# A change to a kernel

A Trainium2 kernel in Tile for eight cores. Each change is traced through the code before it is run; then its result is given, and at the end why.

## The inputs

From the reference program:

~~~python
kernel_name = 'mk_decoder_preln_d1_seqx_r4_e17f54'
~~~

The reference program's inputs, by name, type and shape, before any split over the cores:

~~~text
x: bfloat16 [4, 512, 512]
ctx_2048: bfloat16 [4, 512, 512]
L0_attn_wq: bfloat16 [512, 2048]
L0_attn_wk: bfloat16 [512, 512]
L0_attn_wv: bfloat16 [512, 512]
L0_attn_wo: bfloat16 [2048, 512]
L0_ffn_Wg: bfloat16 [512, 8]
L0_ffn_W1: bfloat16 [8, 512, 704]
L0_ffn_W3: bfloat16 [8, 512, 704]
L0_ffn_W2: bfloat16 [8, 704, 512]
L0_ffn_sw1: bfloat16 [512, 704]
L0_ffn_sw3: bfloat16 [512, 704]
L0_ffn_sw2: bfloat16 [704, 512]
~~~

## The kernel

This version passes the check below.

~~~python
import numpy as np
import ml_dtypes
import concourse.bass as bass
from concourse import mybir
from concourse.masks import make_identity
from concourse.replica_groups import get_cc_xor_peer_info
from concourse.libnrt import logical_to_physical_core_id, get_dma_mask_from_physical, CoreAddress
F32 = mybir.dt.float32
BF = mybir.dt.bfloat16
I32 = mybir.dt.int32
U32 = mybir.dt.uint32
AF = mybir.ActivationFunctionType
ALU = mybir.AluOpType
AX = mybir.AxisListType
POOL = mybir.EngineType.Pool
SPLIT = 2.0 ** 20
SUBN = 1.5 * 2.0 ** 14
GRP = [list(range(8))]
PAIR = [[0, 1], [2, 3], [4, 5], [6, 7]]
MT = [128, 128, 128, 128, 96, 96]
MO = [0, 128, 256, 384, 512, 608]
def input_shard_spec():
    b = ("core_a", "core_b")
    a = ("core_a", "core_b", "hbm")
    return {
        "x": (b, None, None),
        "ctx_2048": (b, None, None),
        "L0_attn_wq": (None, "hbm"),
        "L0_attn_wk": (None, "hbm"),
        "L0_attn_wv": (None, "hbm"),
        "L0_attn_wo": ("hbm", None),
        "L0_ffn_W1": (a, None, None),
        "L0_ffn_W3": (a, None, None),
        "L0_ffn_W2": (a, None, None),
    }
def _rope_table():
    pos = np.arange(512, dtype=np.float32)
    fr = (10000.0 ** (-np.arange(0, 64, 2, dtype=np.float32) / 64)).astype(np.float32)
    th = np.outer(fr, pos).astype(np.float32)
    cs = np.stack([np.cos(th), np.sin(th)], 1)
    return np.tile(cs, (4, 1, 1)).astype(ml_dtypes.bfloat16)
class _InOrder:
    def __init__(self, tc, eng):
        self.tc, self.eng, self.on = tc, eng, False
    def __getattr__(self, name):
        fn = getattr(self.eng, name)
        def call(*a, **k):
            ins = fn(*a, **k)
            return self.tc.keep_in_program_order(ins) if self.on else ins
        return call
def kernel(tc, ins, outs):
    nc = tc.nc
    G, SP = nc.gpsimd, nc.sync
    T, S, V = _InOrder(tc, nc.tensor), _InOrder(tc, nc.scalar), _InOrder(tc, nc.vector)
    pin = tc.keep_in_program_order
    pid = nc.partition_id(engines=[mybir.EngineType.DVE])
    par = pid % 2
    with (
        tc.sbuf_pool(name="cst", bufs=1) as cst,
        tc.sbuf_pool(name="big", bufs=1) as big,
        tc.sbuf_pool(name="wrk", bufs=2) as wrk,
        tc.sbuf_pool(name="sml", bufs=4) as sml,
        tc.psum_pool(name="psA", bufs=2) as psA,
        tc.psum_pool(name="psB", bufs=2) as psB,
        tc.psum_pool(name="psC", bufs=2) as psC,
        tc.tile_pool(name="drm", bufs=1, space=bass.MemoryType.DRAM) as drm,
    ):
        xt = big.tile([128, 4, 512], BF, name="xt")
        xsrc = ins["x"][0].rearrange("(n p) d -> p n d", p=128)
        for t in range(4):
            SP.dma_start(out=xt[:, t], in_=xsrc[:, t])
        wk = big.tile([128, 4, 256], BF, name="wk")
        SP.dma_start(out=wk[:], in_=ins["L0_attn_wk"].rearrange("(n p) d -> p n d", p=128))
        cs = cst.tile([128, 2, 512], BF, name="cs")
        SP.dma_start(out=cs[:], in_=nc.inline_tensor(_rope_table(), name="ropetab")[:])
        wq = big.tile([128, 4, 1024], BF, name="wq", tag="wqsel")
        wqs = ins["L0_attn_wq"].rearrange("(n p) d -> p n d", p=128)
        for t in range(4):
            SP.dma_start(out=wq[:, t], in_=wqs[:, t])
        wv = big.tile([128, 4, 256], BF, name="wv")
        SP.dma_start(out=wv[:], in_=ins["L0_attn_wv"].rearrange("(n p) d -> p n d", p=128))
        cx = big.tile([128, 4, 512], BF, name="cx")
        SP.dma_start(out=cx[:], in_=ins["ctx_2048"][0].rearrange("(n p) d -> p n d", p=128))
        wo = big.tile([128, 8, 512], BF, name="wo")
        SP.dma_start(out=wo[:], in_=ins["L0_attn_wo"].rearrange("(n p) d -> p n d", p=128))
        wg = cst.tile([128, 4, 16], BF, name="wg")
        SP.dma_start(out=wg[:, :, 0:8], in_=ins["L0_ffn_Wg"].rearrange("(n p) d -> p n d", p=128))
        def load_ffn(nm, a1, a3, a2):
            w1 = big.tile([128, 4, 704], BF, name=nm + "1")
            pin(SP.dma_start(out=w1[:], in_=a1.rearrange("(n p) d -> p n d", p=128)))
            w3 = big.tile([128, 4, 704], BF, name=nm + "3")
            pin(SP.dma_start(out=w3[:], in_=a3.rearrange("(n p) d -> p n d", p=128)))
            w2 = big.tile([128, 6, 512], BF, name=nm + "2")
            pin(SP.dma_start(out=w2[:, 0:4], in_=a2[0:512].rearrange("(n p) d -> p n d", p=128)))
            pin(SP.dma_start(out=w2[0:96, 4:6], in_=a2[512:704].rearrange("(n p) d -> p n d", p=96)))
            return w1, w3, w2
        ones = cst.tile([128, 512], BF, name="ones")
        V.memset(ones[:], 1.0)
        wrm = psC.tile([128, 512], F32, name="mm")
        for _ in range(17):
            T.matmul(wrm[:], lhsT=ones[:, 0:128], rhs=ones[:], start=True, stop=True)
        ident = cst.tile([128, 128], BF, name="ident")
        make_identity(nc, ident[:])
        vx = big.tile([128, 4, 4, 65], BF, name="vx")
        def rsqrt(y, var, n, eps=1e-5):
            vh = sml.tile([128, n], F32, name="vh%d" % n)
            V.tensor_scalar(vh[:], var, eps, 0.5, ALU.add, ALU.mult)
            V.tensor_scalar(y.bitcast(I32), vh[:].bitcast(I32), -0.5, float(0x5F3759DF - (1 << 22)), ALU.mult, ALU.add)
            for _ in range(2):
                t = sml.tile([128, n], F32, name="nt%d" % n)
                if n == 1:
                    V.scalar_tensor_tensor(t[:], y, vh[:], y, ALU.mult, ALU.mult)
                else:
                    V.tensor_tensor(t[:], y, y, ALU.mult)
                    V.tensor_tensor(t[:], t[:], vh[:], ALU.mult)
                V.scalar_tensor_tensor(y, t[:], 1.5, y, ALU.subtract, ALU.mult)
            return vh
        def ln_stats(src):
            st = sml.tile([128, 6], F32, name="st")
            V.bn_stats(st[:], src)
            mv = sml.tile([128, 2], F32, name="mv")
            V.bn_aggr(mv[:], st[:])
            return mv
        def transpose4(src, dst, both=True, pool=0):
            ps_, nm_ = ((psC, "mm"), (psB, "pv"), (psA, "big"))[pool]
            tp = ps_.tile([128, 4, 128], BF, name=nm_)
            for k in range(4):
                T.transpose(tp[:, k], src[:, k * 128:(k + 1) * 128], ident[:])
            if both == "act":
                S.copy(dst, tp[:])
            elif both:
                S.copy(dst[:, 0:2], tp[:, 0:2])
                V.tensor_copy(dst[:, 2:4], tp[:, 2:4])
            else:
                V.tensor_copy(dst, tp[:])
        def e4m3_round(q, d, a, b):
            V.scalar_tensor_tensor(d[:, a:b], q[:, a:b], SPLIT, q[:, a:b], ALU.mult, ALU.subtract)
            V.scalar_tensor_tensor(q[:, a:b], q[:, a:b], SPLIT, d[:, a:b], ALU.mult, ALU.subtract)
            V.tensor_scalar(q[:, a:b], q[:, a:b], SUBN, SUBN, ALU.add, ALU.subtract)
        eps = cst.tile([128, 1], F32, name="eps")
        V.memset(eps[:], 1e-5)
        junk = cst.tile([128, 2], F32, name="junk")
        S.activation(junk[:, 0:1], eps[:], AF.Sqrt)
        xnT = big.tile([128, 4, 512], BF, name="xnT", tag="xnh")
        mv4 = cst.tile([128, 4, 2], F32, name="mv4")
        for t in range(4):
            st = sml.tile([128, 6], F32, name="st")
            V.bn_stats(st[:], xt[:, t])
            V.bn_aggr(mv4[:, t], st[:])
        rs4 = cst.tile([128, 4], F32, name="rs4")
        S.activation(rs4[:], mv4[:, :, 1], AF.Sqrt, bias=eps[:])
        pin(S.activation(junk[:, 1:2], eps[:], AF.Exp))
        V.reciprocal(rs4[:], rs4[:])
        for t in range(4):
            xn = wrk.tile([128, 512], BF, name="xn", bufs=4)
            V.tensor_scalar(xn[:], xt[:, t], mv4[:, t, 0:1], rs4[:, t:t + 1], ALU.subtract, ALU.mult)
            tp = (psC, psB)[t // 2].tile([128, 4, 128], BF, name=("mm", "pv")[t // 2])
            for k in range(4):
                T.transpose(tp[:, k], xn[:, k * 128:(k + 1) * 128], ident[:])
            (S.copy, V.tensor_copy)[t // 2](xnT[:, :, t * 128:(t + 1) * 128], tp[:])
        def proj_rope(lhs, outA, outB):
            ps = psA.tile([128, 2, 512], F32, name="big")
            for hf in range(2):
                for k in range(4):
                    T.matmul(ps[:, hf], lhsT=lhs(k, hf), rhs=xnT[:, k], start=(k == 0), stop=(k == 3))
            ab = wrk.tile([128, 2, 512], BF, name="ab")
            S.copy(ab[:], ps[:])
            c = wrk.tile([128, 2, 512], BF, name="rc")
            s = wrk.tile([128, 2, 512], BF, name="rsn")
            V.tensor_mul(c[:], ab[:], cs[:, 0:1].to_broadcast([128, 2, 512]))
            V.tensor_mul(s[:], ab[:], cs[:, 1:2].to_broadcast([128, 2, 512]))
            V.tensor_sub(outA, c[:, 0], s[:, 1])
            V.tensor_add(outB, c[:, 1], s[:, 0])
        kAB = big.tile([128, 2, 512], BF, name="kAB", tag="kx")
        wkp = big.tile([128, 4, 2, 128], BF, name="wkp")
        wk5 = wk[:].rearrange("p k (g h d) -> p k g h d", g=4, h=2)
        for h in range(2):
            G.tensor_copy(wkp[:, :, h].rearrange("p k (g d) -> p k g d", g=4), wk5[:, :, :, h])
        identf = cst.tile([128, 128], F32, name="identf")
        iot8 = cst.tile([128, 8], F32, name="iot8")
        G.iota(iot8[:], pattern=[[1, 8]], base=0, channel_multiplier=0, allow_small_or_imprecise_dtypes=True)
        own1 = cst.tile([128, 1], F32, name="own1")
        V.tensor_copy(own1[:], iot8[:, bass.ds(par, 1)])
        own0 = cst.tile([128, 1], F32, name="own0")
        V.tensor_scalar(own0[:], own1[:], -1.0, 1.0, ALU.mult, ALU.add)
        V.tensor_copy(identf[:], ident[:])
        V.memset(wg[:, :, 8:9], 1.0 / 512.0)
        ca = cst.tile([128, 16], F32, name="ca")
        proj_rope(lambda k, hf: wkp[:, k, hf], kAB[:, 0], kAB[:, 1])
        qAB = big.tile([128, 2, 2, 4, 256], BF, name="qAB", tag="qx")
        wqp = big.tile([128, 4, 8, 128], BF, name="wqp", tag="wqx")
        for k in range(4):
            (V.tensor_copy if k == 3 else G.tensor_copy)(
                wqp[:, k].rearrange("p c (g d) -> p c g d", g=4), wq[:, k].rearrange("p (g c d) -> p c g d", g=4, c=8))
        def q_mm(half, jp, ps, parts):
            for jj, hf in parts:
                for k in range(4):
                    T.matmul(ps[:, jj, hf], lhsT=wqp[:, k, 4 * jp + 2 * jj + hf], rhs=xnT[:, k, 256 * half:256 * half + 256],
                             start=(k == 0), stop=(k == 3))
        def q_rope(half, jp, ps):
            tk = slice(256 * half, 256 * half + 256)
            ab = wrk.tile([128, 2, 2, 256], BF, name="ab")
            S.copy(ab[:], ps[:])
            c = wrk.tile([128, 2, 2, 256], BF, name="rc")
            s = wrk.tile([128, 2, 2, 256], BF, name="rsn")
            for z, dst in ((0, c), (1, s)):
                V.tensor_mul(dst[:].rearrange("p j h t -> p (j h) t"), ab[:].rearrange("p j h t -> p (j h) t"),
                             cs[:, z, tk].unsqueeze(1).to_broadcast([128, 4, 256]))
            V.tensor_sub(qAB[:, 0, half, 2 * jp:2 * jp + 2], c[:, :, 0], s[:, :, 1])
            V.tensor_add(qAB[:, 1, half, 2 * jp:2 * jp + 2], c[:, :, 1], s[:, :, 0])
        HALVES = ((0, 0), (0, 1), (1, 0), (1, 1))
        T.on = S.on = V.on = True
        for half, jp in ((0, 0), (0, 1), (1, 0), (1, 1)):
            qp = psA.tile([128, 2, 2, 256], F32, name="big")
            q_mm(half, jp, qp, HALVES)
            q_rope(half, jp, qp)
        G.memset(vx[:, :, :, 64:65], 1.0)
        def v_proj(t):
            if True:
                ps = psC.tile([128, 256], F32, name="mm")
                for k in range(4):
                    T.matmul(ps[:], lhsT=xnT[:, k, t * 128:(t + 1) * 128], rhs=wv[:, k], start=(k == 0), stop=(k == 3))
                S.copy(vx[:, t, :, 0:64], ps[:].rearrange("p (g d) -> p g d", g=4))
        pts, ob, oTs = {}, {}, {}
        QI = {1: 0, 3: 1, 0: 2, 2: 3}
        rcs = cst.tile([128, 4, 16], F32, name="rcs")
        KBS = {qb: [qb] + list(range(qb)) for qb in range(4)}
        def scores(qb, kb, gp, warm=0, wide=True):
            if gp == 0:
                pts[qb, kb] = wrk.tile([128, 4, 4, 128], BF, name="pt", bufs=8)
            qs = slice(qb % 2 * 128, qb % 2 * 128 + 128)
            sp = psA.tile([128, 2, 512], F32, name="big")
            for _ in range(warm):
                T.matmul(sp[:, 0], lhsT=ones[:, 0:128], rhs=ones[:], start=True, stop=True)
            for gl in range(2 if wide else 0):
                r = slice(64 * gl, 64 * gl + 64)
                T.matmul(sp[:, gl], lhsT=k2[r, gp, kb * 128:(kb + 1) * 128], rhs=q2[r, gp, qb // 2, :, qs],
                         start=True, stop=True, tile_position=(64 * gl, 0))
            for hf in range(0 if wide else 2):
                for g in (2 * gp, 2 * gp + 1):
                    r = slice(32 * g, 32 * g + 32)
                    T.matmul(sp[:, g % 2], lhsT=kAB[r, hf, kb * 128:(kb + 1) * 128],
                             rhs=qAB[r, hf, qb // 2, :, qs], start=(hf == 0), stop=(hf == 1),
                             tile_position=(32 * g, 0))
            sl = pts[qb, kb][:, 2 * gp:2 * gp + 2]
            S.activation(sl.rearrange("p a j q -> p (a j q)"), sp[:].rearrange("p a q -> p (a q)"), AF.Exp, scale=0.125)
            if kb == qb:
                s8 = sl.rearrange("p a j q -> p (a j) q")
                with tc.high_priority():
                    G.affine_select(out=s8, in_=s8, compare_op=ALU.is_ge, fill=0.0, base=0,
                                    pattern=[[0, 8], [1, 128]], channel_multiplier=-1)
        def attn_pv(qb, *gs):
            if 0 in gs:
                ob[qb] = wrk.tile([128, 16, 64], BF, name="o", bufs=2)
            for g in gs:
                pv = psB.tile([128, 4, 65], F32, name="pv")
                for j in range(4):
                    for kb in KBS[qb]:
                        T.matmul(pv[:, j], lhsT=pts[qb, kb][:, g, j], rhs=vx[:, kb, g], start=(kb == qb), stop=(kb == KBS[qb][-1]))
                rc = rcs[:, QI[qb], 4 * g:4 * g + 4]
                V.reciprocal(rc, pv[:, :, 64])
                V.tensor_tensor(ob[qb][:, 4 * g:4 * g + 4], pv[:, :, 0:64], rc.unsqueeze(2).to_broadcast([128, 4, 64]), ALU.mult)
        def attn_tr(qb, *hs, both=False, pool=0):
            if 0 in hs:
                oTs[qb] = wrk.tile([128, 8, 128], BF, name="oT")
            o2 = ob[qb][:].rearrange("p h d -> p (h d)")
            for h in hs:
                transpose4(o2[:, 512 * h:512 * h + 512], oTs[qb][:, 4 * h:4 * h + 4], both=both, pool=pool)
        wps = {}
        def attn_wo(qb, *cs_, add=True, alloc=True):
            if 0 in cs_ and alloc:
                wps[qb] = psC.tile([128, 512], F32, name="mm")
            for c in cs_:
                T.matmul(wps[qb][:], lhsT=oTs[qb][:, c], rhs=wo[:, c], start=(c == 0), stop=(c == 7))
            if 7 in cs_:
                attn_fin({3: 0, 1: 0, 2: 1, 0: 1}[qb], {3: 0, 2: 0, 1: 1, 0: 1}[qb], wps[qb], add)
        part = [big.tile([128, 2, 512], BF, name=f"part{i}") for i in range(2)]
        acc = [big.tile([128, 512], F32, name=f"acc{i}") for i in range(2)]
        def attn_fin(i, slot, ps, add=True):
            S.copy(part[i][:, slot], ps[:])
            if add:
                attn_acc(i, slot, ps)
        def attn_acc(i, slot, ps):
            own = (own1, own0)[slot]
            if slot == 1:
                xo = xt[:].rearrange("p a d -> p (a d)")[:, bass.ds((par * 2 + (1 - i)) * 512, 512)]
                V.scalar_tensor_tensor(acc[i][:], ps[:], own[:], xo, ALU.mult, ALU.add)
            else:
                V.scalar_tensor_tensor(acc[i][:], ps[:], own[:], acc[i][:], ALU.mult, ALU.add)
        recvs = [big.tile([128, 512], BF, name=f"recv{i}") for i in range(2)]
        def exchange(i):
            recv = recvs[i]
            with tc.collective(replica_groups=GRP, shared_outs=[recv[:]], sems=1, alternate_barrier_sems=True) as cc:
                (r,) = cc.sems
                for arm in tc.SwitchCoreId([POOL], n=512):
                    p = get_cc_xor_peer_info(arm.logical, 1, node_id_4=arm.node_id_4)
                    cc.remote_dma(recv[:], part[i][:, arm.logical % 2], remote_sem=r, pid=p.peer_pid,
                                  routing_id=p.peer_routing_id, dma_engine_mask=p.peer_dma_mask)
                cc.wait_inc(r, 16, acquire=[recv[:]])
        x2 = big.tile([128, 2, 512], F32, name="x2")
        x3 = [big.tile([128, 512], BF, name=f"x3_{i}") for i in range(2)]
        x3T = big.tile([128, 4, 256], BF, name="x3T")
        rs3 = cst.tile([128, 2], F32, name="rs3")
        l8 = cst.tile([128, 2, 8], F32, name="l8")
        m8 = cst.tile([128, 2, 8], F32, name="m8")
        oh = cst.tile([128, 2, 8], BF, name="oh")
        xall = [big.tile([128, 8, 512], BF, name=f"xall{i}", tag=("wqx", "qx")[i]) for i in range(2)]
        ohall = cst.tile([128, 8, 16], BF, name="ohall")
        hS = big.tile([128, 6, 256], BF, name="hS")
        s2 = [dict(), dict()]
        def std_of(var):
            sd = sml.tile([128, 1], F32, name="sd")
            S.activation(sd[:], var, AF.Sqrt, bias=eps[:])
            return sd
        def s2_x1(i):
            x1 = wrk.tile([128, 512], F32, name="x1")
            (G, V)[i].tensor_tensor(x1[:], acc[i][:], recvs[i][:], ALU.add)
            s2[i]["x1"] = x1
        def s2_stats(i):
            s2[i]["mv"] = ln_stats(s2[i]["x1"][:])
        def s2_center(i):
            x1, mv = s2[i]["x1"], s2[i]["mv"]
            if i:
                s2[i]["sd"] = std_of(mv[:, 1:2])
                s2_x1b(i)
            xc = wrk.tile([128, 512], F32, name="xc", tag="rsn")
            V.tensor_scalar(xc[:], x1[:], mv[:, 0:1], None, ALU.subtract)
            am = sml.tile([128, 4], F32, name="am")
            cl = sml.tile([128, 1], F32, name="cl")
            if i:
                V.tensor_scalar(cl[:], s2[i]["sd"][:], 1e-4, None, ALU.mult)
            V.tensor_reduce(am[:], xc[:].rearrange("p (b k) -> p b k", b=4), axis=AX.X, op=ALU.max,
                            apply_absolute_value=True)
            s2[i].update(xc=xc, am=am, cl=cl)
        def s2_scale(i):
            am, cl, mv = s2[i]["am"], s2[i]["cl"], s2[i]["mv"]
            rs = sml.tile([128, 1], F32, name="rs")
            if not i:
                vh = rsqrt(rs[:], mv[:, 1:2], 1)
                V.tensor_scalar(cl[:], vh[:], rs[:], 2e-4, ALU.mult, ALU.mult)
            ainv = sml.tile([128, 4], F32, name="ainv")
            V.tensor_scalar(ainv[:], am[:], cl[:], 1.0 / 448.0, ALU.max, ALU.mult)
            asc = sml.tile([128, 4], F32, name="asc")
            V.reciprocal(asc[:], ainv[:])
            dsc = sml.tile([128, 4], F32, name="dsc")
            if not i:
                V.tensor_scalar(dsc[:], ainv[:], rs[:], None, ALU.mult)
            s2[i].update(ainv=ainv, asc=asc, rs=rs, dsc=dsc, dq=wrk.tile([128, 4, 128], BF, name="adq", tag="o", bufs=2))
        def s2_mul(i, *bs):
            xc, asc = s2[i]["xc"], s2[i]["asc"]
            for b in bs:
                xb = xc[:, b * 128:(b + 1) * 128]
                V.tensor_scalar(xb, xb, asc[:, b:b + 1], None, ALU.mult)
        def s2_split(i, a, b):
            xc = s2[i]["xc"]
            c = wrk.tile([128, 512], F32, name="qc", tag="rc")
            d = wrk.tile([128, 512], F32, name="qd", tag="ab")
            V.tensor_scalar(c[:, a:b], xc[:, a:b], SPLIT + 1.0, None, ALU.mult)
            pin(G.tensor_tensor(d[:, a:b], c[:, a:b], xc[:, a:b], ALU.subtract))
            pin(G.tensor_tensor(xc[:, a:b], c[:, a:b], d[:, a:b], ALU.subtract))
        def s2_subn(i, a, b):
            xq = s2[i]["xc"][:, a:b]
            V.tensor_scalar(xq, xq, SUBN, SUBN, ALU.add, ALU.subtract)
        def s2_roundB():
            xc, asc = s2[1]["xc"], s2[1]["asc"]
            d = wrk.tile([128, 256], F32, name="qdl", tag="qdl", bufs=1)
            x4 = xc[:, 256:512].rearrange("p (b k) -> p b k", b=2)
            pin(G.tensor_tensor(x4, x4, asc[:, 2:4].unsqueeze(2).to_broadcast([128, 2, 128]), ALU.mult))
            s2_mul(1, 0, 1)
            s2_subn(0, 0, 512)
            s2_deq(0, 0, 1, 2, 3)
            s2_split(1, 256, 512)
            V.scalar_tensor_tensor(d[:], xc[:, 0:256], SPLIT, xc[:, 0:256], ALU.mult, ALU.subtract)
            V.scalar_tensor_tensor(xc[:, 0:256], xc[:, 0:256], SPLIT, d[:], ALU.mult, ALU.subtract)
            s2_subn(1, 0, 256)
            V.reciprocal(s2[1]["rs"][:], s2[1]["sd"][:])
            V.tensor_scalar(s2[1]["dsc"][:], s2[1]["ainv"][:], s2[1]["rs"][:], None, ALU.mult)
            s2_deq(1, 0, 1)
            s2_dT(0, both=False)
            s2_lg(0)
            s2_xattn(0, 0, 1)
            s2_subn(1, 256, 512)
            s2_deq(1, 2, 3)
        def s2_x1b(i):
            x1b = wrk.tile([128, 512], BF, name="x1b")
            S.copy(x1b[:], s2[i]["x1"][:])
            s2[i]["x1b"] = x1b
        def s2_deq(i, *bs):
            dq, xc, dsc = s2[i]["dq"], s2[i]["xc"], s2[i]["dsc"]
            for b in bs:
                xb = xc[:, b * 128:(b + 1) * 128]
                if b < 3 + (1 - i):
                    S.activation(dq[:, b], xb, AF.Copy, scale=dsc[:, b:b + 1])
                else:
                    V.tensor_scalar(dq[:, b], xb, dsc[:, b:b + 1], None, ALU.mult)
        def s2_x1T(i):
            x1T = wrk.tile([128, 4, 128], BF, name="x1T", tag="oT")
            transpose4(s2[i]["x1b"][:], x1T[:], both="act")
            s2[i]["x1T"] = x1T
        def s2_dT(i, both=True):
            dT = wrk.tile([128, 4, 128], BF, name="dT")
            transpose4(s2[i]["dq"][:].rearrange("p b k -> p (b k)"), dT[:], both=both)
            s2[i]["dT"] = dT
        def s2_lg(i):
            x1T, dT = s2[i]["x1T"], s2[i]["dT"]
            lg = psB.tile([128, 16], F32, name="pv")
            for k in range(4):
                T.matmul(lg[:, 0:9], lhsT=x1T[:, k], rhs=wg[:, k, 0:9], start=(k == 0), stop=False)
            for k in range(4):
                T.matmul(lg[:, 0:9], lhsT=dT[:, k], rhs=gw[:, k, 0:9], start=False, stop=(k == 3))
            s2[i]["lg"] = lg
        def s2_xattn(i, *ks):
            if 0 in ks:
                s2[i]["ps"] = psC.tile([128, 512], F32, name="mm")
            ps = s2[i]["ps"]
            for k in ks:
                T.matmul(ps[:], lhsT=s2[i]["dT"][:, k], rhs=wT[:, k], start=(k == 0), stop=(k == 3))
        def s2_gates():
            nm = sml.tile([128, 2], F32, name="nm2")
            i8 = sml.tile([128, 2, 8], U32, name="i8")
            ixf = sml.tile([128, 2], F32, name="ixf")
            L = [(1 - i, s2[i]["lg"]) for i in range(2)]
            for lt, lg in L:
                V.tensor_scalar(nm[:, lt:lt + 1], lg[:, 8:9], -1.0, None, ALU.mult)
            for lt, lg in L:
                V.scalar_tensor_tensor(l8[:, lt], cw[:], nm[:, lt:lt + 1], lg[:, 0:8], ALU.mult, ALU.add)
            for lt, lg in L:
                V.max(m8[:, lt], l8[:, lt])
            for lt, lg in L:
                V.max_index(i8[:, lt], m8[:, lt], l8[:, lt])
            V.tensor_copy(ixf[:], i8[:, :, 0])
            for lt, lg in L:
                V.tensor_scalar(oh[:, lt], iot8[:], ixf[:, lt:lt + 1], None, ALU.is_equal)
        def s2_x2(i):
            lt = 1 - i
            if i:
                xa = wrk.tile([128, 512], F32, name="xa", tag="ab")
                S.copy(xa[:], s2[i]["ps"][:])
                pin(G.tensor_tensor(x2[:, lt], s2[i]["x1"][:], xa[:], ALU.add))
            else:
                V.tensor_tensor(x2[:, lt], s2[i]["x1"][:], s2[i]["ps"][:], ALU.add)
        def s2_x3a(i):
            s2[i]["mv3"] = ln_stats(x2[:, 1 - i])
            s2[i]["sd3"] = std_of(s2[i]["mv3"][:, 1:2])
        def s2_x3b(i):
            lt, mv, sd = 1 - i, s2[i]["mv3"], s2[i]["sd3"]
            V.reciprocal(rs3[:, lt:lt + 1], sd[:])
            V.tensor_scalar(x3[lt][:], x2[:, lt], mv[:, 0:1], rs3[:, lt:lt + 1], ALU.subtract, ALU.mult)
        def warm(n, pool=0):
            wm = psB.tile([128, 1, 512], F32, name="pv") if pool else psA.tile([128, 2, 512], F32, name="big")
            for _ in range(n):
                T.matmul(wm[:, 0], lhsT=ones[:, 0:128], rhs=ones[:], start=True, stop=True)
        def s2_x3T(lt):
            transpose4(x3[lt][:], x3T[:, :, lt * 128:lt * 128 + 128], both="act")
        ustr = cst.tile([128, 128], BF, name="ustr")
        G.memset(ustr[:], 1.0)
        G.affine_select(out=ustr[:], in_=ustr[:], compare_op=ALU.is_gt, fill=0.0, base=0,
                        pattern=[[1, 128]], channel_multiplier=-1)
        em = cst.tile([128, 8], F32, name="em")
        V.tensor_reduce(em[:], identf[:].rearrange("p (t e) -> p e t", e=8), axis=AX.X, op=ALU.add)
        tpre = cst.tile([128, 16, 8], BF, name="tpre")
        V.tensor_copy(tpre[:], em[:].unsqueeze(1).to_broadcast([128, 16, 8]))
        G.affine_select(out=tpre[:], in_=tpre[:], compare_op=ALU.is_gt, fill=0.0, base=0,
                        pattern=[[8, 16], [0, 8]], channel_multiplier=-1)
        iot = cst.tile([128, 256], BF, name="iot")
        G.iota(iot[:], pattern=[[1, 256]], base=1, channel_multiplier=0, allow_small_or_imprecise_dtypes=True)
        GRPS = ((0, 4, 128), (4, 6, 96))
        def ffn_mm(w1, w3, rhs, cols, grp):
            m0, m1, w = GRPS[grp]
            pp = (psA.tile([128, 2, 4, 128], F32, name="big") if grp == 0 else
                  psB.tile([128, 2, 2, 128], F32, name="pv"))
            for a, ww in enumerate((w1, w3)):
                for m in range(m0, m1):
                    for k in range(4):
                        T.matmul(pp[0:w, a, m - m0], lhsT=ww[:, k, MO[m]:MO[m] + w], rhs=rhs[:, k, cols],
                                 start=(k == 0), stop=(k == 3))
            return pp
        def act_th(pp, grp):
            m0, m1, w = GRPS[grp]
            n = m1 - m0
            th = wrk.tile([128, 4, 128], F32, name="th", tag="ab")
            S.activation(th[0:w, 0:n], pp[0:w, 0, 0:n], AF.Tanh, scale=0.5)
            return th
        def act_u(th, pp, grp):
            m0, m1, w = GRPS[grp]
            n = m1 - m0
            u = wrk.tile([128, 4, 128], F32, name="sg", tag="rc")
            V.scalar_tensor_tensor(u[0:w, 0:n], th[0:w, 0:n], 1.0, pp[0:w, 0, 0:n], ALU.add, ALU.mult)
            return u
        def act_h(u, pp, hT, cols, grp):
            m0, m1, w = GRPS[grp]
            n = m1 - m0
            V.scalar_tensor_tensor(hT[0:w, m0:m1, cols], u[0:w, 0:n], 0.5, pp[0:w, 1, 0:n], ALU.mult, ALU.mult)
        def ffn_act(pp, hT, cols, grp):
            act_h(act_u(act_th(pp, grp), pp, grp), pp, hT, cols, grp)
        def ffn_up(w1, w3, rhs, hT, cols):
            for grp in range(2):
                ffn_act(ffn_mm(w1, w3, rhs, cols, grp), hT, cols, grp)
        def ffn_down(w2, hT, c):
            ps = psC.tile([128, 512], F32, name="mm")
            for m in range(6):
                T.matmul(ps[:], lhsT=hT[0:MT[m], m, c * 128:(c + 1) * 128], rhs=w2[0:MT[m], m], start=(m == 0), stop=(m == 5))
            return ps
        rt = {}
        def count():
            oha = ohall[:].rearrange("p r f -> p (r f)")
            ct = psB.tile([128, 128], F32, name="pv")
            T.matmul(ct[:], lhsT=oha, rhs=ones[:, 0:128], start=True, stop=True)
            cnt = cst.tile([128, 128], BF, name="cnt")
            S.copy(cnt[:], ct[:])
            pos = psB.tile([128, 16, 8], F32, name="pv")
            T.matmul(pos[:].rearrange("p t e -> p (t e)"), lhsT=ustr[:], rhs=oha, start=True, stop=False)
            T.matmul(pos[:].rearrange("p t e -> p (t e)"), lhsT=cnt[:], rhs=tpre[:].rearrange("p t e -> p (t e)"), start=False, stop=True)
            rt.update(pos=pos)
        def ranks():
            pos = rt["pos"]
            pm = cst.tile([128, 16], F32, name="pm")
            V.scalar_tensor_tensor(pm[:].unsqueeze(1), pos[:].rearrange("p t e -> p e t")[:, bass.ds(pid, 1)], 1.0,
                                   ohall[:].rearrange("p r (l e) -> p e (r l)", e=8)[:, bass.ds(pid, 1)], ALU.add, ALU.mult)
            po = cst.tile([128, 2, 8], F32, name="po")
            V.tensor_tensor(po[:].rearrange("p l e -> p (l e)"), pos[:].rearrange("p t e -> p (t e)")[:, bass.ds(pid * 16, 16)],
                            oh[:].rearrange("p l e -> p (l e)"), ALU.mult)
            rt.update(pm=pm, po=po)
        tokv = cst.tile([128, 16, 2], BF, name="tokv")
        G.iota(tokv[:, :, 0], pattern=[[0, 16]], base=0, channel_multiplier=1, allow_small_or_imprecise_dtypes=True)
        G.iota(tokv[:, :, 1].rearrange("p (r l) -> p r l", l=2), pattern=[[128, 8], [1024, 2]], base=0, channel_multiplier=0, allow_small_or_imprecise_dtypes=True)
        GMAX = 1e26
        flags = {}
        def guard_ne(i):
            rr = rcs[:, 2 * i:2 * i + 2].rearrange("p a h -> p (a h)")
            cl = sml.tile([128, 32], F32, name="gcl")
            V.tensor_scalar(cl[:], rr, 1.0 / GMAX, GMAX, ALU.max, ALU.min)
            ne = sml.tile([128, 32], BF, name="gne")
            V.tensor_tensor(ne[:], cl[:], rr, ALU.not_equal)
            return ne
        def guard_flag(i, ne):
            cn = psB.tile([1, 32], F32, name="pv")
            T.matmul(cn[:], lhsT=ones[:, 0:1], rhs=ne[:], start=True, stop=True)
            fl = sml.tile([1, 1], I32, name="gfl")
            V.tensor_reduce(fl[:], cn[:], axis=AX.X, op=ALU.max)
            flags[i] = fl
        def exact_softmax(i):
            rv = nc.values_load(flags[i][0:1, 0:1], min_val=0, max_val=128)
            on = T.on
            T.on = S.on = V.on = False
            with tc.If(rv != 0):
                if i:
                    V.tensor_copy(s2[0]["x1"][:, 0:1], s2[0]["x1"][:, 0:1])
                go = wrk.tile([128, 1280], BF, name="go", tag="pt", bufs=8)
                scs = [wrk.tile([128, 512], F32, name="gsc", tag="pt", bufs=8) for _ in range(2)]
                pps = [wrk.tile([128, 2, 512], BF, name="gp", tag="pt", bufs=8) for _ in range(2)]
                for qb in (1 - i, 3 - i):
                    nk = (qb + 1) * 128
                    ob[qb] = go[:, 0:1024].rearrange("p (h d) -> p h d", h=16)
                    qj = go[:, 1024:1280].rearrange("p (a q) -> p a q", a=2)
                    with tc.For_i(0, 4, 1) as j:
                        V.tensor_copy(qj.unsqueeze(2), qAB[:, :, qb // 2, bass.ds(j, 1), qb % 2 * 128:qb % 2 * 128 + 128])
                        for g in range(4):
                            r = slice(32 * g, 32 * g + 32)
                            sp = psA.tile([128, 512], F32, name="big")
                            for hf in range(2):
                                T.matmul(sp[:, 0:nk], lhsT=qj[r, hf],
                                         rhs=kAB[r, hf, 0:nk], start=(hf == 0), stop=(hf == 1), tile_position=(32 * g, 0))
                            sc, pp = scs[g % 2], pps[g % 2]
                            S.copy(sc[:, 0:nk], sp[:, 0:nk])
                            G.affine_select(out=sc[:, nk - 128:nk], in_=sc[:, nk - 128:nk], compare_op=ALU.is_ge,
                                            fill=-3e38, base=0, pattern=[[-1, 128]], channel_multiplier=1)
                            mx = sml.tile([128, 1], F32, name="gmx")
                            V.tensor_reduce(mx[:], sc[:, 0:nk], axis=AX.X, op=ALU.max)
                            V.tensor_scalar(mx[:], mx[:], -0.125, None, ALU.mult)
                            p, pT = pp[:, 0], pp[:, 1].rearrange("p (k q) -> p k q", k=4)
                            S.activation(p[:, 0:nk], sc[:, 0:nk], AF.Exp, bias=mx[:], scale=0.125)
                            tp = psA.tile([128, 4, 128], BF, name="big")
                            for kb in range(qb + 1):
                                T.transpose(tp[:, kb], p[:, kb * 128:(kb + 1) * 128], ident[:])
                            V.tensor_copy(pT[:, 0:qb + 1], tp[:, 0:qb + 1])
                            pv = psB.tile([128, 65], F32, name="pv")
                            for kb in range(qb + 1):
                                T.matmul(pv[:], lhsT=pT[:, kb], rhs=vx[:, kb, g], start=(kb == 0), stop=(kb == qb))
                            rc = sml.tile([128, 1], F32, name="grc")
                            V.reciprocal(rc[:], pv[:, 64:65])
                            V.tensor_scalar(ob[qb][:, bass.ds(j + 4 * g, 1)].rearrange("p a d -> p (a d)"), pv[:, 0:64], rc[:], None, ALU.mult)
                    attn_tr(qb, 0, 1)
                    attn_wo(qb, *range(8), add=(qb < 2), alloc=(qb < 2))
            T.on = S.on = V.on = on
        V.tensor_reduce(ca[:], cx[:].rearrange("p n (b k) -> p (n b) k", b=4), axis=AX.X, op=ALU.max,
                        apply_absolute_value=True)
        scores(1, 1, 0, wide=False)
        v_proj(0)
        k2 = big.tile([128, 2, 512], BF, name="k2")
        q2 = big.tile([128, 2, 2, 4, 256], BF, name="q2")
        def widen(dst, src):
            for gp in range(2):
                for hf in range(2):
                    pin(SP.dma_start(out=dst[:, gp].rearrange("(a h) t -> h a t", h=2)[hf],
                                     in_=src[64 * gp:64 * gp + 64, hf]))
        q2f, qABf = q2[:].rearrange("p g b j t -> p g (b j t)"), qAB[:].rearrange("p h b j t -> p h (b j t)")
        widen(k2[:], kAB[:])
        for ts in (slice(0, 1024), slice(1024, 1536), slice(1536, 2048)):
            widen(q2f[:, :, ts], qABf[:, :, ts])
        sw = load_ffn("sw", ins["L0_ffn_sw1"], ins["L0_ffn_sw3"], ins["L0_ffn_sw2"])
        ew = load_ffn("ew", ins["L0_ffn_W1"][0], ins["L0_ffn_W3"][0], ins["L0_ffn_W2"][0])
        scores(1, 1, 1, wide=False)
        cwp = psB.tile([128, 8], F32, name="pv")
        for k in range(4):
            T.matmul(cwp[:], lhsT=ones[:, 0:128], rhs=wg[:, k, 0:8], start=(k == 0), stop=(k == 3))
        cw = cst.tile([128, 8], F32, name="cw")
        V.tensor_copy(cw[:], cwp[:])
        scores(1, 0, 0)
        v_proj(1)
        scores(1, 0, 1)
        v_proj(2)
        scores(0, 0, 0)
        v_proj(3)
        scores(0, 0, 1)
        wT = big.tile([128, 4, 512], BF, name="wT")
        cqa = big.tile([128, 4, 512], F32, name="cqa", tag="wqsel")
        cq, cdq = [], []
        def ctx_mul(n):
            q = cqa[:, n]
            G.tensor_tensor(q.rearrange("p (b k) -> p b k", b=4), cx[:, n].rearrange("p (b k) -> p b k", b=4),
                            csc[:, n * 4:n * 4 + 4].unsqueeze(2).to_broadcast([128, 4, 128]), ALU.mult)
            cq.append(q)
        def ctx_split(n):
            c = wrk.tile([128, 512], F32, name="cc", tag="rc")
            d = wrk.tile([128, 512], F32, name="cd", tag="x1")
            V.tensor_scalar(c[:], cq[n], SPLIT + 1.0, None, ALU.mult)
            pin(G.tensor_tensor(d[:], c[:], cq[n], ALU.subtract))
            pin(G.tensor_tensor(cq[n], c[:], d[:], ALU.subtract))
        def ctx_end(n):
            V.tensor_scalar(cq[n], cq[n], SUBN, SUBN, ALU.add, ALU.subtract)
            ctx_deq(n)
        def ctx_deq(n):
            dq = wrk.tile([128, 512], BF, name="cdq", tag="xn", bufs=4)
            G.tensor_tensor(dq[:].rearrange("p (b k) -> p b k", b=4), cq[n].rearrange("p (b k) -> p b k", b=4),
                            cinv[:, n * 4:n * 4 + 4].unsqueeze(2).to_broadcast([128, 4, 128]), ALU.mult)
            cdq.append(dq)
        ctd = {}
        def ctx_step(n, k):
            if k == 0:
                ctd[n] = wrk.tile([128, 512], F32, name="cd", tag="x1")
                V.scalar_tensor_tensor(ctd[n][:], cq[n], SPLIT, cq[n], ALU.mult, ALU.subtract)
            elif k == 1:
                V.scalar_tensor_tensor(cq[n], cq[n], SPLIT, ctd[n][:], ALU.mult, ALU.subtract)
            else:
                V.tensor_scalar(cq[n], cq[n], SUBN, SUBN, ALU.add, ALU.subtract)
                ctx_deq(n)
        def ctx_round(n):
            d = wrk.tile([128, 512], F32, name="cd", tag="x1")
            e4m3_round(cq[n], d, 0, 512)
            ctx_deq(n)
        attn_pv(1, 0)
        scores(3, 3, 0)
        attn_pv(1, 1)
        scores(3, 3, 1)
        cps = psC.tile([16, 128], F32, name="mm")
        T.transpose(cps[:], ca[:], identf[:])
        cm = cst.tile([16, 1], F32, name="cm")
        V.tensor_reduce(cm[:], cps[:], axis=AX.X, op=ALU.max)
        cmb = cst.tile([16, 128], F32, name="cmb")
        V.tensor_copy(cmb[:], cm[:].to_broadcast([16, 128]))
        attn_pv(1, 2)
        scores(3, 0, 0)
        attn_pv(1, 3)
        attn_tr(1, 0)
        scores(3, 0, 1)
        attn_pv(0, 0)
        cps2 = psC.tile([128, 16], F32, name="mm")
        T.matmul(cps2[:], lhsT=cmb[:], rhs=identf[0:16, 0:16], start=True, stop=True)
        cinv = cst.tile([128, 16], F32, name="cinv")
        V.tensor_scalar(cinv[:], cps2[:], 1e-6, 1.0 / 448.0, ALU.max, ALU.mult)
        csc = cst.tile([128, 16], F32, name="csc")
        V.reciprocal(csc[:], cinv[:])
        for n in range(4):
            ctx_mul(n)
        attn_tr(1, 1)
        scores(3, 1, 0)
        attn_pv(0, 1)
        attn_wo(1, 0, 1, 2)
        scores(3, 1, 1)
        attn_pv(0, 2)
        attn_wo(1, 3, 4, 5)
        scores(3, 2, 0)
        attn_pv(0, 3)
        attn_wo(1, 6, 7)
        ctx_step(0, 0)
        scores(3, 2, 1)
        attn_tr(0, 0)
        ctx_step(0, 1)
        scores(2, 2, 0)
        attn_tr(0, 1)
        ctx_step(0, 2)
        attn_pv(3, 0)
        scores(2, 2, 1)
        attn_wo(0, 0, 1, 2)
        ctx_step(1, 0)
        attn_pv(3, 1)
        scores(2, 0, 0)
        attn_wo(0, 3, 4, 5)
        ctx_step(1, 1)
        attn_pv(3, 2)
        scores(2, 0, 1)
        attn_wo(0, 6, 7)
        ctx_step(1, 2)
        attn_pv(3, 3)
        gne = guard_ne(0)
        scores(2, 1, 0)
        attn_tr(3, 0)
        guard_flag(0, gne)
        attn_tr(3, 1)
        scores(2, 1, 1)
        ctx_split(2)
        ctx_split(3)
        attn_wo(3, 0, 1, 2, 3, 4, 5, 6, 7, add=False)
        exact_softmax(0)
        exchange(0)
        attn_acc(0, 0, wps[3])
        warm(3, 1)
        attn_pv(2, 0, 1)
        ctx_end(2)
        ctx_end(3)
        attn_pv(2, 2, 3)
        attn_tr(2, 0, both="act", pool=2)
        gne = guard_ne(1)
        attn_tr(2, 1, both="act", pool=2)
        s2_x1(0)
        s2_stats(0)
        s2_center(0)
        attn_wo(2, 0, 1)
        guard_flag(1, gne)
        attn_wo(2, 2, 3)
        attn_wo(2, 4, 5, 6, 7, add=False)
        exact_softmax(1)
        exchange(1)
        one = sml.tile([128, 1], F32, name="one")
        V.tensor_scalar(one[:], s2[0]["x1"][:, 0:1], 0.0, 1.0, ALU.mult, ALU.add)
        std_of(one[:])
        s2_scale(0)
        x4 = s2[0]["xc"][:].rearrange("p (b k) -> p b k", b=4)
        pin(G.tensor_tensor(x4, x4, s2[0]["asc"][:].unsqueeze(2).to_broadcast([128, 4, 128]), ALU.mult))
        attn_acc(1, 0, wps[2])
        s2_split(0, 0, 512)
        s2_x1b(0)
        for n in range(4):
            transpose4(cdq[n][:], wT[:, :, n * 128:(n + 1) * 128], both="act", pool=n % 2)
            if n == 1:
                warm(6)
        gps = psB.tile([128, 4, 16], F32, name="pv")
        for k in range(4):
            for n in range(4):
                T.matmul(gps[:, k, 0:9], lhsT=cdq[n][:, k * 128:(k + 1) * 128], rhs=wg[:, n, 0:9], start=(n == 0), stop=(n == 3))
        gw = cst.tile([128, 4, 16], BF, name="gw")
        S.copy(gw[:, :, 0:9], gps[:, :, 0:9])
        s2_x1(1)
        s2_stats(1)
        s2_x1T(0)
        s2_center(1)
        s2_scale(1)
        warm(2)
        s2_x1T(1)
        warm(6)
        s2_roundB()
        s2_dT(1)
        s2_xattn(0, 2, 3)
        s2_x2(0)
        s2_x3a(0)
        s2_lg(1)
        s2_xattn(1, 0, 1, 2, 3)
        warm(9)
        s2_x2(1)
        s2_gates()
        x3all = drm.tile([2048, 512], BF, name="x3all")
        x3v = x3all[:].rearrange("(s r p) f -> s r p f", r=8, s=2)
        with tc.collective(replica_groups=GRP, shared_outs=[ohall[:], x3all[:]], sems=3,
                           alternate_barrier_sems=True) as cc:
            for r, dst, src, pat in zip(cc.sems, (ohall[:], x3v[1], x3v[0]),
                                        (oh[:].rearrange("p a e -> p (a e)"), x3[1][:], x3[0][:]), range(3)):
                if pat == 1:
                    s2_x3b(0)
                    s2_x3T(1)
                    count()
                    s2_x3a(1)
                if pat == 2:
                    f0 = ffn_mm(sw[0], sw[1], x3T, slice(128, 256), 0)
                    ranks()
                    s2_x3b(1)
                inc = cc.remote_dma_broadcast_einops(dst, src, remote_sem=r,
                                                     repeat="R p f -> S R p f" if pat else "R p f -> S p R f")
                if pat == 0:
                    cc.wait_inc(r, inc, acquire=[dst])
            for half, r in ((1, cc.sems[1]), (0, cc.sems[2])):
                cc.wait_inc(r, inc, acquire=[x3all[1024 * half:1024 * half + 1024]])
        c1 = slice(128, 256)
        def shared_down(lt):
            ps = ffn_down(sw[2], hS, lt)
            V.tensor_tensor(x2[:, lt], x2[:, lt], ps[:], ALU.add)
        pm, po = rt["pm"], rt["po"]
        sel = big.tile([128, 16, 256], BF, name="sel", tag="wqsel")
        c0 = slice(0, 128)
        f1 = ffn_mm(sw[0], sw[1], x3T, c1, 1)
        th0 = act_th(f0, 0)
        s2_x3T(0)
        ip = psC.tile([128, 2, 2], F32, name="mm")
        for t in range(16):
            (G.tensor_scalar if t % 4 == 2 else V.tensor_scalar)(sel[:, t], iot[:], pm[:, t:t + 1], None, ALU.is_equal)
            for c in range(2):
                T.matmul(ip[:, c], lhsT=sel[:, t, c * 128:(c + 1) * 128], rhs=tokv[:, t], start=(t == c == 0), stop=(t == 15 and c == 1))
        g1 = ffn_mm(sw[0], sw[1], x3T, c0, 1)
        th1 = act_th(f1, 1)
        u0 = act_u(th0, f0, 0)
        sidx = cst.tile([128, 2], U32, name="sidx")
        with nc.allow_low_precision(reason="integers below 2048"):
            V.tensor_reduce(sidx[:], ip[:], axis=AX.X, op=ALU.add)
        xg = big.tile([128, 2, 512], BF, name="xg")
        for c in range(2):
            G.indirect_dma_start(xg[:, c], None, x3all[:], bass.IndirectOffsetOnAxis(sidx[:, c:c + 1], 0))
        act_h(u0, f0, hS, c1, 0)
        for c in (1, 0):
            pin(G.memset(xall[c][:], 0.0))
        act_h(act_u(th1, f1, 1), f1, hS, c1, 1)
        ffn_act(g1, hS, c0, 1)
        g0 = ffn_mm(sw[0], sw[1], x3T, c0, 0)
        warm(2)
        xdT = big.tile([128, 4, 256], BF, name="xdT", tag="kx")
        transpose4(xg[:, 0], xdT[:, :, 0:128])
        ffn_act(g0, hS, c0, 0)
        hE = big.tile([128, 6, 256], BF, name="hE", tag="xnh")
        oeall = drm.tile([2048, 512], BF, name="oeall")
        oev = oeall[:].rearrange("(s r p) f -> s r p f", r=8, s=2)
        oe = [big.tile([128, 512], BF, name=f"oe{c}") for c in range(2)]
        with tc.collective(replica_groups=GRP, shared_outs=[oeall[:]], sems=1, alternate_barrier_sems=True) as cc:
            (r,) = cc.sems
            inc = 0
            cc_ = [slice(c * 128, c * 128 + 128) for c in range(2)]
            pp = [[None, None], [None, None]]
            for c, grp in ((0, 0), (0, 1), (1, 0), (1, 1)):
                pp[c][grp] = ffn_mm(ew[0], ew[1], xdT, cc_[c], grp)
                if c == grp == 0:
                    transpose4(xg[:, 1], xdT[:, :, 128:256])
                ffn_act(pp[c][grp], hE, cc_[c], grp)
                if c == 1:
                    ps = ffn_down(ew[2], hE, grp)
                    S.copy(oe[grp][:], ps[:])
                    inc += cc.remote_dma_broadcast_einops(oev[grp], oe[grp][:], remote_sem=r, repeat="R p f -> S R p f")
            shared_down(1)
            pn = cst.tile([128, 2], F32, name="pn")
            V.tensor_reduce(pn[:], po[:], axis=AX.X, op=ALU.add)
            ohf = cst.tile([128, 2, 8], F32, name="ohf")
            V.tensor_tensor(ohf[:], oh[:], iot8[:].unsqueeze(1).to_broadcast([128, 2, 8]), ALU.mult)
            en = cst.tile([128, 2], F32, name="en")
            V.tensor_reduce(en[:], ohf[:], axis=AX.X, op=ALU.add)
            kp = cst.tile([128, 2], F32, name="kp")
            V.tensor_scalar(kp[:], pn[:], 256.0, None, ALU.is_lt)
            V.tensor_scalar(pn[:], pn[:], 255.0, None, ALU.min)
            V.scalar_tensor_tensor(en[:], en[:], 128.0, pn[:], ALU.mult, ALU.add)
            V.tensor_scalar(pn[:], pn[:], 128.0, 896.0, ALU.is_ge, ALU.mult)
            V.tensor_tensor(pn[:], pn[:], en[:], ALU.add)
            fidx = cst.tile([128, 2], U32, name="fidx")
            V.tensor_copy(fidx[:], pn[:])
            gk = cst.tile([128, 2], F32, name="gk")
            for lt in range(2):
                nm = sml.tile([128, 1], F32, name="gnm")
                V.scalar_tensor_tensor(nm[:], m8[:, lt, 0:1], -1.0, rs3[:, lt:lt + 1], ALU.mult, ALU.mult)
                e8 = sml.tile([128, 8], F32, name="e8")
                es = sml.tile([128, 1], F32, name="es")
                S.activation(e8[:], l8[:, lt], AF.Exp, bias=nm[:], scale=rs3[:, lt:lt + 1], accum_out=es[:])
                gt_ = sml.tile([128, 1], F32, name="gt_")
                V.reciprocal(gt_[:], es[:])
                V.tensor_tensor(gk[:, lt:lt + 1], gt_[:], kp[:, lt:lt + 1], ALU.mult)
            shared_down(0)
            T.on = S.on = V.on = False
            cc.wait_inc(r, inc, acquire=[oeall[:]])
        fin = big.tile([128, 2, 512], BF, name="fin")
        gt = big.tile([128, 2, 512], BF, name="gt")
        for c in (1, 0):
            G.indirect_dma_start(gt[:, c], None, oeall[:], bass.IndirectOffsetOnAxis(fidx[:, c:c + 1], 0))
            V.scalar_tensor_tensor(fin[:, c], gt[:, c], gk[:, c:c + 1], x2[:, c], ALU.mult, ALU.add)
        with tc.collective(replica_groups=GRP, shared_outs=[xall[0][:], xall[1][:]], sems=4, alternate_barrier_sems=True) as cc:
            for arm in tc.SwitchCoreId([POOL], n=512):
                rank = arm.logical % 8
                peers = {x: get_cc_xor_peer_info(arm.logical, x, node_id_4=arm.node_id_4) for x in range(1, 8)}
                if rank == 0:
                    cc.wait_entry_barrier(synchronizes=[xall[0][:], xall[1][:]])
                for c in (1, 0):
                    if rank:
                        p = peers[rank]
                        cc.remote_dma(xall[c][:, rank], fin[:, c], remote_sem=cc.sems[2 * c + rank // 4], pid=p.peer_pid,
                                      routing_id=p.peer_routing_id, dma_engine_mask=p.peer_dma_mask)
                        continue
                    for far, xs in enumerate(((1, 2, 3), (4, 5, 6, 7))):
                        cc.wait_inc(cc.sems[2 * c + far], sum(bin(peers[x].peer_dma_mask).count("1") for x in xs),
                                    acquire=[xall[c][:, xs[0]:xs[-1] + 1]])
        od = outs[0][:, :, :].rearrange("b (n p) d -> p (b n) d", p=128).rearrange("p (n c) d -> c p n d", c=2)
        for c in (1, 0):
            S.dma_start(out=od[c][:, 0], in_=fin[:, c])
        for c in (1, 0):
            SP.dma_start(out=od[c][:, 1:4], in_=xall[c][:, 1:4])
            S.dma_start(out=od[c][:, 4:8], in_=xall[c][:, 4:8])
~~~

## The check

Each version is built for the chip and then run in the instruction-level simulator with its race detector on. The run must end, and the outputs must be finite and agree with the reference within bounds. A version can fail by a data race, a semaphore race, a deadlock, NaN or inf, wrong values, a read of memory that it has not written, or a refusal by the build. The simulator fills memory that was never written with NaN and refuses most reads of bytes that still belong to an earlier tile. Tile gives a tile its slot at its first write; tiles of one tag take their slots in the order in which the code first writes them, while other ready work may be reordered; a deadlock over slots is found when the kernel is built. The race detector takes semaphore waits and drains, with what follows from them, as order. Queue order serves between TensorE's matmuls and transposes, except in the row-tile case below; on another engine it does not order a compute instruction's write after an earlier compute instruction's read, whatever the distance. It also counts as data races, when nothing orders them, two engines on one PSUM bank and 32-partition quadrant, reads included; two matmuls from different row tiles of one tiling mode into one bank and quadrant; and two Pool instructions in which different Q7 cores both read or both write the same 16 partitions, the cores being counted from each operand's start partition. A wait on an engine's compute instruction covers its earlier compute instructions. Most reads of SBUF or PSUM bytes last written under another tensor's name are refused, padding included.

## Change 1, to the kernel above

~~~diff
--- before.py
+++ after.py
@@ -267,12 +267,12 @@
             for h in hs:
                 transpose4(o2[:, 512 * h:512 * h + 512], oTs[qb][:, 4 * h:4 * h + 4], both=both, pool=pool)
         wps = {}
-        def attn_wo(qb, *cs_, add=True, alloc=True):
+        def attn_wo(qb, *cs_, add=True, alloc=True, fin=True):
             if 0 in cs_ and alloc:
                 wps[qb] = psC.tile([128, 512], F32, name="mm")
             for c in cs_:
                 T.matmul(wps[qb][:], lhsT=oTs[qb][:, c], rhs=wo[:, c], start=(c == 0), stop=(c == 7))
-            if 7 in cs_:
+            if 7 in cs_ and fin:
                 attn_fin({3: 0, 1: 0, 2: 1, 0: 1}[qb], {3: 0, 2: 0, 1: 1, 0: 1}[qb], wps[qb], add)
         part = [big.tile([128, 2, 512], BF, name=f"part{i}") for i in range(2)]
         acc = [big.tile([128, 512], F32, name=f"acc{i}") for i in range(2)]
@@ -551,7 +551,8 @@
                 pps = [wrk.tile([128, 2, 512], BF, name="gp", tag="pt", bufs=8) for _ in range(2)]
                 for qb in (1 - i, 3 - i):
                     nk = (qb + 1) * 128
-                    ob[qb] = go[:, 0:1024].rearrange("p (h d) -> p h d", h=16)
+                    if qb != 3:
+                        ob[qb] = go[:, 0:1024].rearrange("p (h d) -> p h d", h=16)
                     qj = go[:, 1024:1280].rearrange("p (a q) -> p a q", a=2)
                     with tc.For_i(0, 4, 1) as j:
                         V.tensor_copy(qj.unsqueeze(2), qAB[:, :, qb // 2, bass.ds(j, 1), qb % 2 * 128:qb % 2 * 128 + 128])
@@ -580,8 +581,9 @@
                             rc = sml.tile([128, 1], F32, name="grc")
                             V.reciprocal(rc[:], pv[:, 64:65])
                             V.tensor_scalar(ob[qb][:, bass.ds(j + 4 * g, 1)].rearrange("p a d -> p (a d)"), pv[:, 0:64], rc[:], None, ALU.mult)
-                    attn_tr(qb, 0, 1)
-                    attn_wo(qb, *range(8), add=(qb < 2), alloc=(qb < 2))
+                    if qb != 3:
+                        attn_tr(qb, 0, 1)
+                        attn_wo(qb, *range(8), add=(qb < 2), alloc=(qb < 2))
             T.on = S.on = V.on = on
         V.tensor_reduce(ca[:], cx[:].rearrange("p n (b k) -> p (n b) k", b=4), axis=AX.X, op=ALU.max,
                         apply_absolute_value=True)
@@ -685,42 +687,44 @@
         attn_wo(1, 6, 7)
         ctx_step(0, 0)
         scores(3, 2, 1)
+        ctx_step(0, 1)
         attn_tr(0, 0)
-        ctx_step(0, 1)
         scores(2, 2, 0)
         attn_tr(0, 1)
         ctx_step(0, 2)
+        attn_wo(0, 0, 1, 2)
         attn_pv(3, 0)
         scores(2, 2, 1)
-        attn_wo(0, 0, 1, 2)
-        ctx_step(1, 0)
         attn_pv(3, 1)
         scores(2, 0, 0)
-        attn_wo(0, 3, 4, 5)
+        attn_pv(3, 2)
+        attn_pv(3, 3)
+        scores(2, 0, 1)
+        gne = guard_ne(0)
+        attn_wo(0, 3)
+        guard_flag(0, gne)
+        scores(2, 1, 0)
+        ctx_split(2)
+        attn_wo(0, 4, 5)
+        scores(2, 1, 1)
+        attn_wo(0, 6, 7, fin=False)
+        exact_softmax(0)
+        attn_tr(3, 0)
+        attn_tr(3, 1)
+        attn_pv(2, 0)
+        S.copy(part[1][:, 1], wps[0][:])
+        attn_acc(1, 1, wps[0])
+        ctx_step(1, 0)
+        attn_wo(3, 0, 1, 2, 3, 4, 5, 6, 7, add=False)
+        exchange(0)
         ctx_step(1, 1)
-        attn_pv(3, 2)
-        scores(2, 0, 1)
-        attn_wo(0, 6, 7)
-        ctx_step(1, 2)
-        attn_pv(3, 3)
-        gne = guard_ne(0)
-        scores(2, 1, 0)
-        attn_tr(3, 0)
-        guard_flag(0, gne)
-        attn_tr(3, 1)
-        scores(2, 1, 1)
-        ctx_split(2)
+        attn_acc(0, 0, wps[3])
+        attn_pv(2, 1)
         ctx_split(3)
-        attn_wo(3, 0, 1, 2, 3, 4, 5, 6, 7, add=False)
-        exact_softmax(0)
-        exchange(0)
-        attn_acc(0, 0, wps[3])
-        warm(3, 1)
-        attn_pv(2, 0, 1)
-        ctx_end(2)
-        ctx_end(3)
         attn_pv(2, 2, 3)
         attn_tr(2, 0, both="act", pool=2)
+        ctx_step(1, 2)
+        ctx_end(2)
         gne = guard_ne(1)
         attn_tr(2, 1, both="act", pool=2)
         s2_x1(0)
@@ -735,6 +739,7 @@
         one = sml.tile([128, 1], F32, name="one")
         V.tensor_scalar(one[:], s2[0]["x1"][:, 0:1], 0.0, 1.0, ALU.mult, ALU.add)
         std_of(one[:])
+        ctx_end(3)
         s2_scale(0)
         x4 = s2[0]["xc"][:].rearrange("p (b k) -> p b k", b=4)
         pin(G.tensor_tensor(x4, x4, s2[0]["asc"][:].unsqueeze(2).to_broadcast([128, 4, 128]), ALU.mult))
~~~

### Trace

1. Hunks in order.
 - `attn_wo` gains `fin=True`, which gates `attn_fin`.
 - `exact_softmax`: for qb 3, `ob[3]` is no longer rebound to `go`, and `attn_tr`/`attn_wo` are skipped. This touches tags `o`, `oT` and `mm`.
 - Main sequence: `ctx_step(0, 1)` moves up, `attn_wo(0, ...)` is re-spread, and `attn_pv(3, 1)` to `(3, 3)` come earlier. `exact_softmax(0)` now precedes `attn_tr(3, ...)` and `attn_wo(3, ...)`. The finish of `wps[0]` is written out after it, and `warm(3, 1)` goes. `ctx_step(1, *)`, `ctx_split(3)`, `ctx_end(2)` and part of `attn_pv(2)` move.
 - `ctx_end(3)` moves behind `std_of(one[:])`.

2. Values of the delayed finish. `attn_wo(0, 6, 7, fin=False)` ends the group with c=7, stop=True. The old `attn_fin` for qb 0 had i=1, slot=1, add=True, meaning `S.copy(part[1][:, 1], ps[:])` and `attn_acc(1, 1, ps)`. The new lines `S.copy(part[1][:, 1], wps[0][:])` and `attn_acc(1, 1, wps[0])` are those two. Does `exact_softmax(0)` rebind `wps[0]` first? It runs qb 1 and 3; only `wps[1]` is rebound. `acc[1]` is written here first and then by `attn_acc(1, 0, wps[2])`, so the order is kept.

3. Guard branch of pass 0.
 - qb 1: `ob[1]` becomes the `go` view; transposes, eight matmuls, `attn_fin(0, 0→slot 1)` rewrite `part[0][:, 1]` and `acc[0]`, as before.
 - qb 3: the loop j=0..3, g=0..3 writes `ob[3][:, bass.ds(j + 4 * g, 1)]`, i.e. heads 0,4,8,12, then up to 3,7,11,15: all 16. `ob[3]` is the `[128, 16, 64]` BF tile of `attn_pv(3, 0)`, indexed like the old view.
 - After the branch `attn_tr(3, 0)` and `attn_tr(3, 1)` read that same tile, so taken or not, it holds good values.
 - Is the flag complete? `guard_ne(0)` reads `rcs[:, 0:2]`, which are `QI` 1→0 and 3→1; `attn_pv(3, 3)` stands before it. Closed.
 - Pass 1 runs qb 0 and 2, so `qb != 3` leaves it unchanged.

4. psC, tag `mm`, two slots. `transpose4` with pool 0 also uses it.
 - Order: `cps`, tp(1,0), `cps2`, tp(1,1), `wps[1]`, tp(0,0), tp(0,1), `wps[0]`; then in the branch tp, tp, `wps[1]'`; then tp(3,0), tp(3,1), `wps[3]`.
 - `wps[0]` now stays live across the branch and both tp(3). Can the other tiles pass through one slot? In the branch the first tp is freed by its copy, then the second, then `wps[1]'` is freed by `attn_fin`. None of these readers waits on a release of `wps[0]`.
 - The old code would deadlock under strict rotation too, since `wps[3]` spanned tp, tp, `wps[1]'`, tp, tp. Slots come from a free pool, so one free slot suffices.
 - After the branch, tp(3,0) and tp(3,1) follow each other through the spare slot, with V copies that are ahead of everything else on V. The `S.copy` and `attn_acc(1, 1, ...)` precede `attn_wo(3, ...)`, which needs only tp(3,1)'s slot.
 - Later `wps[2]` takes the slot of `wps[0]`. `wps[3]` is freed by `attn_acc(0, 0, wps[3])` before `exact_softmax(1)`, which needs one spare. No cycle.

5. Banks. Each psC tile has its own bank, so the long group of `wps[0]`, with `scores` and `guard_flag` matmuls between, cannot lose its bits: those go to psA and psB. The Trainium skill's PSUM page says `first_mm` clears only the bank that holds the output. S and V both read `wps[0]`; these are separate accesses to one bank, which Tile's bank tracking serialises, as in `attn_fin`.

6. Tag `pt`, 8 slots. Ten tiles: (1,1),(1,0),(0,0),(3,3),(3,0),(3,1),(3,2),(2,2),(2,0),(2,1). The last two need the slots of qb 1, read out by `attn_pv(1, ...)`. At the branch (2,2),(2,0),(2,1) are live: 3. `go`, two `gsc`, two `gp` need 5: 3+5=8. The (3,*) tiles must be free: `attn_pv(3, 0)` to `(3, 3)` all precede the branch. `attn_pv(2, 0)` follows and its three tiles are untouched.

7. Tags `o` and `oT`, two slots each.
 - `o`: `ob[1]`, `ob[0]`, `ob[3]`, `ob[2]`. `ob[3]` replaces `ob[1]`, whose reads end at `attn_tr(1, 1)`; `ob[2]` replaces `ob[0]`, done at `attn_tr(0, 1)`. `ob[1]` is alive with `ob[0]`: two.
 - `oT`: at the branch `oTs[0]` has been read by c=6,7. `oTs[1]'` and then `oTs[3]` find room. `attn_wo(3, ...)` reads the single `oTs[3]` filled by h=0,1.

8. Order of the ctx lists. `ctx_deq` appends to `cdq`, later indexed by n. Would the new order swap entries? The calls are `ctx_step(0, 2)`, `ctx_step(1, 2)`, `ctx_end(2)`, `ctx_end(3)`: 0,1,2,3. `ctx_end(3)` stands before the `wT` transposes that read `cdq[3]`. `cq` is filled by `ctx_mul` earlier, and `ctx_split(2)`, `(3)` precede their `ctx_end`.

9. Tag `x1`, two slots: ctd[0], d of split 2, ctd[1], d of split 3, x1(0), x1(1). ctd[1] lives from `ctx_step(1, 0)` to `ctx_step(1, 1)`, with `exchange(0)` between and no new `x1` tile. Split 3's d is written by G once split 2's is free. x1(0) takes ctd[1]'s slot, already read out. Tag `rc`: split 3's c is read by G before any later `qc`. Nothing holds both slots in a loop.

10. Pool and the exchange. `ctx_split(3)`'s pinned Pool instructions now stand after `exchange(0)`, so they may sit behind `cc.wait_inc(r, 16, ...)`. Does the exchange wait on them? It sends `part[0]`, written by S from `wps[1]` and `wps[3]` before it. Every core sends before it waits, and nothing in that chain needs cq[3]. `exchange(1)` needs `part[1]`: slot 1 from the written-out copy, slot 0 from `attn_wo(2, ...)`. `ctx_end(3)` on V after it is not needed by either send.

11. V, T and S sequences. The `guard_flag` matmul needs `ne`, whose V instructions follow `attn_pv(3, 3)`, whose matmuls precede on T. `attn_wo(0, 0, 1, 2)` needs the copy of `attn_tr(0, 0)`, earlier on V. `ctx_step(0, 1)` before `attn_tr(0, 0)` needs only `ctd[0]`, made earlier on V, and `cq[0]`, which `ctx_step(0, 0)` already read. Removing `warm(3, 1)` drops a psB tile without readers.

12. Weighing. Operands are of kinds already legal, and no buffer grows. The riskiest access is the read of `ob[3]` after a branch that may rewrite it, together with `wps[0]` held across that branch; the full 16-head loop and the spare `mm` slot close these. The forecast is a pass, with residual doubt over slot behaviour inside the branch.

Verdict before the run: it passes the check (chance of passing: 87 in 100).

### Result

The version deadlocked.

~~~text
concourse.bass_interp.DeadlockException: Deadlock detected!
Tile mm_910 (needed by I-806, BassTileConditionalBlock from kernel.py::546) is waiting for a slot of tag 'mm' (without tag= or offset=, a tile's tag is its name) of pool 'psC' (bufs=2); only 1 of that tag's slots is held (by mm_670), but this control-flow block can't start until as many are free as its body uses.
If the tiles on a line above must be live at the same time, raise bufs= for their tag or give some of them another tag.
Core 0, ins I-1048, InstMatmult from kernel.py::48 deadlocked waiting for instruction I-970, InstTensorScalarPtr from kernel.py::48 to complete in instruction I-1048
Core 0, ins I-1048, InstMatmult from kernel.py::48 deadlocked waiting for instruction I-923, InstMatmult from kernel.py::48 to start in instruction I-1048
Core 0, ins I-1051, InstMatmult from kernel.py::48 deadlocked waiting for instruction I-995, InstTensorScalarPtr from /
~~~

## Trying a fix

The message says block I-806 needs tile `mm_910` of tag `mm`, two slots, while one is held by `mm_670`. The block is the `tc.If` of `exact_softmax(0)`; the held tile is by the code's order `wps[0]`. `fin=False` moved its last readers, `S.copy(part[1][:, 1], wps[0][:])` and `attn_acc(1, 1, wps[0])`, behind the block. By the message, this block starts only when as many slots are free as its body uses. For qb 1 the body makes two transpose tiles and `wps[1]`, so it likely uses both slots. The old body also used the outer `wps[3]`, which likely left one to its own tiles; `if qb != 3` removed that. The I-1048 lines concern a matmul waiting on others; the last is cut. A repair can free `wps[0]` first: both readers go before the block. Pass 1 keeps `wps[2]` inside its body.

~~~diff
--- before.py
+++ after.py
@@ -709,10 +709,10 @@
         scores(2, 1, 1)
         attn_wo(0, 6, 7, fin=False)
+        S.copy(part[1][:, 1], wps[0][:])
+        attn_acc(1, 1, wps[0])
         exact_softmax(0)
         attn_tr(3, 0)
         attn_tr(3, 1)
         attn_pv(2, 0)
-        S.copy(part[1][:, 1], wps[0][:])
-        attn_acc(1, 1, wps[0])
         ctx_step(1, 0)
         attn_wo(3, 0, 1, 2, 3, 4, 5, 6, 7, add=False)
~~~

With both readers of `wps[0]` ahead of the block, no `mm` tile is live across it, so both slots are free. Pass 0 rewrites only `part[0]` and `acc[0]`, so the values of `part[1]` and `acc[1]` stand. No tile is added: tag `pt` still counts 3 held plus 5 used, 8 in all. What remains is a second slot fault at another tag, or at the later pinned `ctx_split(3)`, that the first message hid. Chance of passing: 84 in 100.

The patched version passed the check.

The run confirms that finishing `wps[0]` before `exact_softmax(0)` removes the deadlock; how the body shares its slots stays inferred, and the patched version was not run on a chip. The patch cures the fault and gives up the delayed finish. "Pass 0 rewrites only `part[0]` and `acc[0]`" is too narrow: it also rewrites `ob[3]`. Another place is `attn_tr(qb, 0, 1)` in the branch, whose `pool=` could name `psA`.

## Why change 1 failed

The rule that decides comes from the message: a control-flow block "can't start until as many are free as its body uses". The ring likely closes on the Vector engine, where `attn_acc(1, 1, wps[0])` is kept behind the copies of `attn_tr(3, ...)`, and those wait for transposes that read `ob[3]`, which the block writes. Before the change, `attn_fin` ran inside `attn_wo(0, 6, 7)`, ahead of the block.

On a chip. The build stops while the instructions are being ordered, so no program exists and nothing reaches a chip.

The trace in hindsight. Step 4 went wrong. It asked the right question, whether the other tiles pass through one slot, and answered "one free slot suffices". It freed the body's tiles one by one, as if the body's instructions competed singly for slots. Its "None of these readers waits on a release of `wps[0]`" and its "No cycle" are therefore false: the block that contains those readers waits as a whole for that release. It also leaned on "The old code would deadlock under strict rotation too", without asking how the tile held there differed.

The printed code showed the difference. In the old block `attn_wo` for qb 3 runs with `alloc=False` on `wps[3]`, so the held tile takes part in the body's own work; `wps[0]` is foreign to the new body, and its readers stand after it. Tile schedules an `If` as a discrete unit, so the demand of the whole body should have been set against the free slots: two against one, since the message refuses the block with one of two slots held. Step 6 made that kind of sum for `pt`, 3+5=8, but step 4 did not for `mm`. Step 12 rested on "the spare `mm` slot" and falls with it.

Step 10 also erred, without effect on the result, in letting Pool instructions sit behind `cc.wait_inc(r, 16, ...)`: by default that call only declares a coming count and holds no engine, and this core's later accesses to the buffer in `acquire=`, here `recv`, wait for it.

To carry over. When a change keeps a tile live across a Tile `If` that does not use it, with its readers after the block, set the slots the body uses of that tag against those left free at its start. A sequence that fits through one slot instruction by instruction is not enough.
